# A change to a kernel

A Trainium2 kernel in raw Bass for eight cores. Each change is traced through the code before it is run; then its result is given, and at the end why.

## The inputs

From the reference program:

~~~python
kernel_name = 'mk_decoder_preln_d1_seqx_r4_9e0da5'
~~~

The reference program's inputs, by name, type and shape, before any split over the cores:

~~~text
x: float32 [32, 128, 256]
ctx_1024: float32 [32, 128, 256]
L0_attn_time_decay: float32 [256]
L0_attn_time_first: float32 [256]
L0_attn_time_mix_k: float32 [1, 1, 256]
L0_attn_time_mix_v: float32 [1, 1, 256]
L0_attn_time_mix_r: float32 [1, 1, 256]
L0_attn_W_key: float32 [256, 256]
L0_attn_W_value: float32 [256, 256]
L0_attn_W_receptance: float32 [256, 256]
L0_attn_W_output: float32 [256, 256]
L0_xattn_Wi: float32 [256, 256]
L0_xattn_bi: float32 [256]
L0_xattn_Wg: float32 [256, 256]
L0_xattn_bg: float32 [256]
L0_xattn_A: float32 [256, 256]
L0_xattn_Bm: float32 [256, 256]
L0_xattn_Wo: float32 [256, 256]
L0_xattn_bo: float32 [256]
L0_xattn_decay: float32 [1, 16, 1]
L0_ffn_w_gate: float32 [1024, 256]
L0_ffn_w_up: float32 [1024, 256]
L0_ffn_w_down: float32 [256, 1024]
~~~

## The kernel

This version passes the check below. Parts that the changes do not touch are left out, as marked.

~~~python
from collections import namedtuple
from contextlib import ExitStack
import concourse.bass as bass
from concourse import mybir
F32 = mybir.dt.float32
F16 = mybir.dt.float16
BF16 = mybir.dt.bfloat16
ALU = mybir.AluOpType
ACT = mybir.ActivationFunctionType
AX = mybir.AxisListType
CORES = 8
BATCH, T, D = 32, 128, 256
B = BATCH // CORES
INNER = 1024
P = 128
H = D // P
# ... lines 17 to 31 left out
TOKMAX = SMAX * B
Chunk = namedtuple("Chunk", "c p steps n first end seg set")
def make_chunks():
    out, t, seen = [], 0, {}
    for c, s in enumerate(STEPS):
        k = seen.get(s, 0)
        seen[s] = k + 1
        out.append(Chunk(c, c % 2, s, s * B, t, t + s, s + 1, (s, k % 2)))
        t += s
    return out
CHUNKS = make_chunks()
FIRST, SECOND, LAST = CHUNKS[0], CHUNKS[1], CHUNKS[-1]
SETS = sorted({s.set for s in CHUNKS})
# ... lines 45 to 58 left out
RING_STEPS = sorted([fill_step(j) for j in range(RING_READY, GROUPS)] + [keep_step(j) for j in range(GROUPS)]
                    + [s.end for s in CHUNKS[:-1]])
def ring_done(g):
    return 1 + RING_READY + sum(at <= g for at in RING_STEPS)
COLS = ["decay_rate", "first", "mix_k", "mix_v", "mix_r", "bi", "bg", "retain"]
def wait(eng, sem, value):
    if value > 0:
        eng.wait_ge(sem, value)
def run(step, start, pre, post, late, once, end):
    for piece, *part in start:
        piece(*part)
    for g in range(T):
        if step is not None:
            step(CHUNKS[[s.end > g for s in CHUNKS].index(True)], g)
# ... lines 73 to 75 left out
        for s in CHUNKS[:-1]:
            for at, piece, *part in (late if s.c == NCH - 2 else post):
                if s.end + at == g:
                    piece(s, *part)
        for s in CHUNKS[1:]:
# ... lines 81 to 83 left out
    for piece, *part in end:
# ... lines 85 to 93 left out
def decoder_layer(nc, x_d, ctx_d, cols_d, wk_d, wv_d, wr_d, wo_d, wi_d, wg_d, a_d, bm_d, wx_d,
                  bo_d, gate_d, up_d, down_d, out_d):
    with ExitStack() as ctx:
        def sb(name, shape, dt=F32):
            return ctx.enter_context(nc.sbuf_tensor(name, shape, dt))
        def sem(name):
            return ctx.enter_context(nc.semaphore(name))
        def sems(*names):
            return [sem(n) for n in names]
# ... lines 103 to 107 left out
        ps_a = bank("ps_a")
        ps_x = bank("ps_x")
        ps_f = bank("ps_f")
        ps_gu = pair(bank, "ps_gu")
        ps_ring = bank("ps_ring")
        cols = sb("cols", [P, len(COLS), H])
        wk, wv, wr, wo, wi, wg, wx = (sb(n, [P, H, D]) for n in ("wk", "wv", "wr", "wo", "wi", "wg", "wx"))
        w_now, w_before = ([sb(f"{n}{i}", [P, H, D]) for i in range(3)] for n in ("w_now", "w_before"))
        unmix = sb("unmix", [P, 3, H])
# ... lines 117 to 130 left out
        def seg_tile(name, s):
            return sb(f"{name}_{s[0]}_{s[1]}", [P, H, B, s[0] + 1])
        def step_tile(name, s):
            return sb(f"{name}_{s[0]}_{s[1]}", [P, H, B, s[0]])
        dec_seg = {n: sb(f"dec_seg{n}", [P, H, B, n + 1]) for n in sorted(set(STEPS))}
        kseg, vseg, oseg, aseg, bseg, bvseg, pseg, qseg = (
            {s: seg_tile(n, s) for s in SETS}
            for n in ("kseg", "vseg", "oseg", "aseg", "bseg", "bvseg", "pseg", "qseg"))
        taur1 = step_tile("taur1", FIRST.set)
        dif = [{s: step_tile(f"dif{i}", s) for s in SETS} for i in range(3)]
        taur, ratio, fp, fq, den, rec, num, numg = (
            {s: step_tile(n, s) for s in SETS} for n in ("taur", "ratio", "fp", "fq", "den", "rec", "num", "numg"))
        cin = sb("cin", [P, H, B, T])
        ret_dec = {n: sb(f"ret_dec{n}", [P, H, B, n + 1]) for n in sorted(set(STEPS))}
        cseg, rseg = ({s: seg_tile(n, s) for s in SETS} for n in ("cseg", "rseg"))
        xin = sb("xin", [P, NCH, D])
        x2bo = sb("x2bo", [P, NCH, D])
        xn1, x2, xn2, x3, xc3, ot = (pair(sb, n, [P, D]) for n in ("xn1", "x2", "xn2", "x3", "xc3", "ot"))
# ... lines 149 to 154 stand in the diff
        xqm, xqT = pair(sb, "xqm", [P, D], F16), pair(sb, "xqT", [P, H, P], BF16)
        am3, amc, ramc, qs, sgh, hsc = (pair(sb, n, [P, 1]) for n in ("am3", "amc", "ramc", "qs", "sgh", "hsc"))
        th = pair(sb, "th", [P, UW])
        eg = pair(sb, "eg", [P, UW])
        idle = sb("idle", [P, 1])
        eg_last = sb("eg_last", [P, UNITS, UW])
        hid, hqm = sb("hid", [P, INNER]), sb("hqm", [P, INNER], F16)
        amh, amax, rmax, qh = (sb(n, [P, w]) for n, w in (("amh", UNITS), ("amax", 1), ("rmax", 1), ("qh", 1)))
        hmax, dq = pair(sb, "hmax", [P, 1]), pair(sb, "dq", [P, 1])
        hqT = sb("hqT", [P, NK, P], BF16)
        ld_x = [sem(f"ld_x{c}") for c in range(NCH)]
        ld_small, ld_ctx, ld_bo = sems("ld_small", "ld_ctx", "ld_bo")
        stored = [sem(f"stored{c}") for c in range(NCH)]
        ld_w = {n: sem(f"ld_{n}") for n in ("wk", "wv", "wr", "wo", "wi", "wg", "a", "bm", "wx")}
        ld_ffn = sems("ld_gate", "ld_up", "ld_down")
        zeroed, s_const, s_ident16, s_exp_w, s_cols, s_wdec, s_seg = sems(
            "zeroed", "s_const", "s_ident16", "s_exp_w", "s_cols", "s_wdec", "s_seg")
        s_warm, s_retdec = sem("s_warm"), sem("s_retdec")
        s_sgh, s_hsc, s_dq = sems("s_sgh", "s_hsc", "s_dq")
        s_ab, s_prep, s_ahi, s_alo = sems("s_ab", "s_prep", "s_ahi", "s_alo")
        s_wsum, s_wtot, s_wmean, s_wscale, s_wround, s_wclip, s_wq = sems(
            "s_wsum", "s_wtot", "s_wmean", "s_wscale", "s_wround", "s_wclip", "s_wq")
# ... lines 177 to 182 stand in the diff
        s_dif = sems("s_dif_decay", "s_dif_key", "s_dif_bonus")
        s_kvr = sems("s_k", "s_v", "s_r")
        s_o, s_exp, s_q, s_p, s_bv, carried_o = sems("s_o", "s_exp", "s_q", "s_p", "s_bv", "carried_o")
        carried_q, carried_p, carried_r = sems("carried_q", "carried_p", "carried_r")
        s_fq, s_den, s_rec, s_fp, s_num, s_numg, s_y = sems("s_fq", "s_den", "s_rec", "s_fp", "s_num", "s_numg", "s_y")
        pe_att, s_x2, s_x2bo, pe_xn2T = sems("pe_att", "s_x2", "s_x2bo", "pe_xn2T")
        s_csq, s_retr, s_ret, pe_inp, s_inp, pe_gate, s_tau, s_ginp = sems(
            "s_csq", "s_retr", "s_ret", "pe_inp", "s_inp", "pe_gate", "s_tau", "s_ginp")
        s_hi, s_lo, pe_rec, s_state = sems("s_hi", "s_lo", "pe_rec", "s_state")
        s_ring = sem("s_ring")
        s_taur1, s_silu = sems("s_taur1", "s_silu")
        pe_wx, s_x3, s_am3, s_amc, s_ramc, s_qs, s_xqm, pe_xqT, s_xqT = sems(
            "pe_wx", "s_x3", "s_am3", "s_amc", "s_ramc", "s_qs", "s_xqm", "pe_xqT", "s_xqT")
        pe_gu, s_th, s_eg, s_h, s_amh, s_amax, s_hmax, s_rmax, s_qh = sems(
            "pe_gu", "s_th", "s_eg", "s_h", "s_amh", "s_amax", "s_hmax", "s_rmax", "s_qh")
        pe_hqT, pe_dn, s_out = sems("pe_hqT", "pe_dn", "s_out")
        HALVES = 2
        s_hq, s_hqT = ([sem(f"{n}{q}") for q in range(HALVES)] for n in ("s_hq", "s_hqT"))
        REC_PARTS = [0, 1, 2, 5, 8]
        def hb(t):
            return t.rearrange("p h b t -> p (h b) t")
        def flat(t):
            return t[:].rearrange("p h b t -> p (h b t)")
        def by_tb(t):
            return t.rearrange("p h b t -> p h t b")
        def tokens(t, s):
            return t[:, :, 0:s.n].rearrange("p h (t b) -> p h t b", b=B)
        def halves(ps, s):
            return ps[:, 0:H * s.n].rearrange("p (h n) -> p h n", h=H)
        def kvr_bank(s, i):
            return (ps_a, ps_f, ps_gu[0])[i] if s.c == 0 else ps_a
        def triples(first, n):
            a = first % RING * B * H * 3
            return ps_ring[:, a:a + n * B * H * 3].rearrange("p (b h i) -> p b h i", h=H, i=3)
        def spare_bank(g):
            return ps_rec[1 - CHUNKS[[s.end > g for s in CHUNKS].index(True)].p]
        def hidden_bank(s, u):
            return (*ps_gu, ps_a, ps_x)[u] if s is LAST else ps_gu[u % 2]
        def as_hbt(ps, s):
            return ps[:, 0:H * s.n].rearrange("p (h t b) -> p h b t", h=H, t=s.steps)
        def recs(chunks):
            return (len(REC_PARTS) - 1) * (chunks - 1) + 1 if chunks else 0
        def difference(eng, s, m):
            wait(eng, s_o, s.c + 1)
            before, now = hb(oseg[s.set][:, :, :, 0:s.steps]), hb(oseg[s.set][:, :, :, 1:s.seg])
            k = hb(kseg[s.set][:, :, :, 1:s.seg])
            a, b = ((before, now), (k, now), (before, k))[m]
            eng.tensor_tensor(hb(dif[m][s.set][:]), a, b, ALU.subtract).then_inc(s_dif[m], 1)
        def numerator(eng, s):
# ... lines 232 to 237 stand in the diff
            eng.tensor_tensor(tokens(yT[s.p], s), by_tb(numg[s.set][:]), by_tb(rec[s.set][:]),
                               ALU.mult).then_inc(s_y, 1)
        def normalise(eng, s, k, src, dst):
            n = s.n
            wait(eng, s_rs[k], s.c + 1)
            eng.tensor_scalar(dst, src, mv[k][s.p][0:n, 0:1], rs[k][s.p][0:n, 0:1], ALU.subtract, ALU.mult)\
                .then_inc(s_xn[k], 1)
        def norm1(eng, s):
            normalise(eng, s, 0, xin[0:s.n, s.c, :], xn1[s.p][0:s.n])
        def norm2(eng, s):
            normalise(eng, s, 1, x2[s.p][0:s.n], xn2[s.p][0:s.n])
        def gated_inp(eng, s):
            wait(eng, s_tau, s.c + 1)
            w = slice(0, s.n)
            eng.tensor_tensor(ginp[s.p][:, :, w], tau[s.p][:, :, w], inp[s.p][:, :, w], ALU.mult).then_inc(s_ginp, 1)
        def centre3(eng, s):
            wait(eng, s_mv[2], s.c + 1)
            eng.tensor_scalar(xc3[s.p][0:s.n], x3[s.p][0:s.n], mv[2][s.p][0:s.n, 0:1], None, ALU.subtract)\
                .then_inc(s_xn[2], 1)
        block = ctx.enter_context(nc.Block())
        @block.sync
        def _(sp):
            def load_x(s):
                sp.dma_start(xin[0:s.n, s.c, :], x_d[s.first * B:s.end * B]).then_inc(ld_x[s.c], 16)
            def weight(name, t, src):
# ... lines 263 to 272 stand in the diff
            weight("bm", ab, bm_d)
            sp.dma_start(bo[:], bo_d).then_inc(ld_bo, 16)
            weight("wi", wi, wi_d)
            weight("wg", wg, wg_d)
            for m, src in enumerate((gate_d, up_d, down_d)):
                sp.dma_start(w_in[:, m, :], src).then_inc(ld_ffn[m], 16)
            weight("wx", wx, wx_d)
            for s in CHUNKS[2:]:
                load_x(s)
            for s in CHUNKS:
                sp.wait_ge(s_out, s.c + 1)
                sp.dma_start(out_d[s.first * B:s.end * B], ot[s.p][0:s.n, :]).then_inc(stored[s.c], 16)
            for s in CHUNKS:
                sp.wait_ge(stored[s.c], 16)
        @block.gpsimd
        def _(pool):
# ... lines 289 to 294 left out
            pool.memset(xnT[:, :, 0:B], 0.0)
            first = CHUNKS[0].set
            pool.memset(kseg[first][:, :, :, 0:1], NEG)
            pool.memset(bseg[first][:, :, :, 0:1], 0.0)
            pool.memset(bvseg[first][:, :, :, 0:1], 0.0)
# ... lines 300 to 308 left out
            pool.tensor_scalar(ident16[:], ident[:], 1.0, 0.0, ALU.mult, ALU.add).then_inc(s_ident16, 1)
            def on_pool(piece):
                return lambda s, *part: piece(pool, s, *part)
            def denominator(s):
                wait(pool, s_fq, s.c + 1)
                pool.tensor_scalar(hb(den[s.set][:]), hb(fq[s.set][:]), 2.0, 2.0, ALU.mult, ALU.add).then_inc(s_den, 1)
            def rstd(s, k):
                n = s.n
                wait(pool, s_mv[k], s.c + 1)
                pool.tensor_tensor(ve[k][s.p][0:n], mv[k][s.p][0:n, 1:2], eps[0:n], ALU.add).then_inc(s_ve[k], 1)
                wait(pool, s_ve[k], s.c + 1)
                pool.tensor_tensor(rs[k][s.p][0:n], ve[k][s.p][0:n], nhalf[0:n], ALU.pow).then_inc(s_rs[k], 1)
            def gate_scales(s):
# ... lines 322 to 325 left out
                pool.tensor_scalar(sgh[p][0:n], amc[p][0:n], w_127[0:n, 0:1], 2.0 if s is LAST else 1.0, ALU.mult,
                                   ALU.mult).then_inc(s_sgh, 1)
                wait(pool, s_sgh, s.c + 1)
                pool.tensor_scalar(hsc[p][0:n], amc[p][0:n], w_127[0:n, 1:2],
                                   1.0 if s is LAST else sgh[p][0:n, 0:1], ALU.mult, ALU.mult).then_inc(s_hsc, 1)
# ... lines 331 to 336 left out
            def mix_weights_r(now):
                if now:
                    pool.wait_ge(ld_small, 16)
                    pool.wait_ge(ld_w["wr"], 16)
                else:
                    pool.wait_ge(s_unmix, 1)
                dst, done = (w_now[2], s_w_now[2]) if now else (w_before[2], s_w_before[2])
                for h in range(H):
                    share = cols[:, 4, h:h + 1] if now else unmix[:, 2, h:h + 1]
                    last = pool.tensor_scalar(dst[:, h], wr[:, h], share, 0.0, ALU.mult, ALU.add)
                last.then_inc(done, 1)
            def carry(s, t_from, t_to, ready, done):
                if s.c + 1 == NCH:
                    return
                wait(pool, ready, s.c + 1)
                pool.tensor_copy(hb(t_to[CHUNKS[s.c + 1].set][:, :, :, 0:1]),
                                 hb(t_from[s.set][:, :, :, s.steps:s.seg])).then_inc(done, 1)
# ... lines 354 to 361 stand in the diff
                pool.tensor_tensor(hb(numg[s.set][:]), hb(taur1[:]), hb(num[s.set][:]), ALU.mult).then_inc(s_numg, 1)
            def residual_bias(s):
                if s.c == 0:
                    pool.wait_ge(ld_bo, 16)
                wait(pool, s_x2, s.c + 1)
                pool.tensor_tensor(x2bo[0:s.n, s.c], x2[s.p][0:s.n], bo[0:s.n], ALU.add).then_inc(s_x2bo, 1)
            def ternary(m, j):
                pool.wait_ge(s_wclip, WPIECES * m + j + 1)
                w = slice(j * WP, (j + 1) * WP)
# ... lines 371 to 377 stand in the diff
            ], pre=[
                (-49, rstd, 0), (-30, on_pool(difference), 0), (-29, on_pool(difference), 1),
                (-28, on_pool(difference), 2), (-25, weigh), (-25, denominator), (-21, on_pool(numerator)),
                (-18, on_pool(quotient)), (-13, rstd, 1), (-5, carry, pseg, bvseg, s_p, carried_p), (-4, residual_bias),
                (-3, carry, qseg, bseg, s_q, carried_q), (-3, carry, oseg, kseg, s_o, carried_o),
                (-3, carry, rseg, cseg, s_retr, carried_r),
                (-3, on_pool(gated_inp)),
            ], post=[(5, on_pool(centre3)), (6, rstd, 2), (9, gate_scales), (32, down_scale)],
                late=[(5, on_pool(centre3)), (6, rstd, 2), (9, gate_scales), (26, down_scale)],
                once=[(4, residual_bias, FIRST)]
                + weight_pieces(ternary, TERNARY_AT),
# ... lines 389 to 394 stand in the diff
            def step(s, g):
                k = g - s.first
                wait(act, pe_rec, g + 1)
                if g == 0 or g in RING_STEPS:
                    act.wait_ge(s_ring, ring_done(g))
                if g == T - 1:
                    state = states[s.p][:, :, k * B:(k + 1) * B]
                else:
                    state = triples(g + 1, 1)[:, :, :, 2].rearrange("p b h -> p h b")
                act.activation(state, halves(ps_rec[s.p], s)[:, :, k * B:(k + 1) * B], ACT.Tanh,
                               scale=1.0 / PRE_SCALE).then_inc(s_state, 1)
            def mix_weights_now(i):
                act.wait_ge(ld_w[("wk", "wv")[i]], 16)
                for h in range(H):
                    last = act.activation(w_now[i][:, h], (wk, wv)[i][:, h], ACT.Copy, scale=cols[:, 2 + i, h:h + 1])
                last.then_inc(s_w_now[i], 1)
            def denominator(s):
                wait(act, s_fq, s.c + 1)
                act.activation(den[s.set][:], fq[s.set][:], ACT.Copy, scale=2.0, bias=2.0).then_inc(s_den, 1)
            def square_ctx(s):
                if s.c == 0:
                    act.wait_ge(ld_ctx, 16)
                act.activation(hb(cseg[s.set][:, :, :, 1:s.seg]), hb(cin[:, :, :, s.first:s.end]), ACT.Square)\
# ... lines 418 to 423 stand in the diff
                wait(act, pe_kvr[0], s.c + 1)
                act.activation(kseg[s.set][:, :, :, 1:s.seg], as_hbt(kvr_bank(s, 0), s), ACT.Copy).then_inc(s_kvr[0], 1)
            def evac_v(s):
                wait(act, pe_kvr[1], s.c + 1)
                act.activation(vseg[s.set][:, :, :, 1:s.seg], as_hbt(kvr_bank(s, 1), s), ACT.Copy).then_inc(s_kvr[1], 1)
            def evac_r(s):
                wait(act, pe_kvr[2], s.c + 1)
                act.activation(taur[s.set][:], as_hbt(kvr_bank(s, 2), s), ACT.Tanh, scale=0.5).then_inc(s_kvr[2], 1)
            def one_more(s):
                wait(act, s_kvr[2], s.c + 1)
                act.activation(taur1[:], taur[s.set][:], ACT.Copy, bias=1.0).then_inc(s_taur1, 1)
            def exp_decay(s):
# ... lines 436 to 438 left out
                for h in range(H):
                    last = act.activation(aseg[s.set][:, h, :, 1:s.seg], dif[0][s.set][:, h], ACT.Exp,
                                          bias=wdec[:, h:h + 1])
                last.then_inc(s_exp, 1)
            def exp_key(s):
                wait(act, s_dif[1], s.c + 1)
                act.activation(hb(bseg[s.set][:, :, :, 1:s.seg]), hb(dif[1][s.set][:]), ACT.Exp).then_inc(s_exp, 1)
            def exp_bonus(s):
                wait(act, s_dif[2], s.c + 1)
                for h in range(H):
                    last = act.activation(ratio[s.set][:, h], dif[2][s.set][:, h], ACT.Exp, bias=nfirst[:, h:h + 1])
                last.then_inc(s_exp, 1)
            def evac_inp(s):
                wait(act, pe_inp, s.c + 1)
                for h in range(H):
                    last = act.activation(inp[s.p][:, h, 0:s.n], halves(ps_x, s)[:, h], ACT.Identity,
                                          bias=cols[:, 5, h:h + 1])
                last.then_inc(s_inp, 1)
            def evac_gate(s):
                wait(act, pe_gate, s.c + 1)
                for h in range(H):
                    last = act.activation(tau[s.p][:, h, 0:s.n], halves(ps_x, s)[:, h], ACT.Tanh,
# ... lines 461 to 477 left out
            def evac_xq(s):
                wait(act, pe_xqT, s.c + 1)
                act.activation(xqT[s.p][:, :, 0:s.n], halves(ps_f, s), ACT.Identity, bias=nmagic16[:, 0:1])\
# ... lines 481 to 498 left out
                wait(act, pe_hqT, HALVES * (s.c - 1) + q + 1)
                w = slice(q * INNER // HALVES, (q + 1) * INNER // HALVES)
                act.activation(hqm[0:s.n, w], hid[0:s.n, w], ACT.Identity, scale=qh[0:s.n, 0:1],
                               bias=magic16[0:s.n, 0:1]).then_inc(s_hq[q], 1)
            def evac_hq(s, q):
                k = NK // HALVES
                wait(act, pe_hqT, HALVES * s.c + q + 1)
                wait(act, pe_dn, s.c)
                act.activation(hqT[:, k * q:k * (q + 1), 0:s.n],
# ... lines 508 to 515 stand in the diff
            ], pre=[
                (-47, evac_norm), (-33, evac_k), (-20, square_ctx), (-29, exp_decay), (-28, exp_key), (-27, exp_bonus), (-26, evac_v),
                (-21, evac_r), (-7, evac_inp), (-4, evac_gate),
            ], post=[
                (9, quantise_x), (11, evac_xq), (14, silu_tanh, 0), (15, silu_tanh, 1), (19, silu_tanh, 2),
                (26, silu_tanh, 3),
                (32, quantise_h, 0), (33, quantise_h, 1), (34, evac_hq, 0), (39, evac_hq, 1),
            ], late=[
                (9, quantise_x), (11, evac_xq), (14, silu_tanh, 0), (15, silu_tanh, 1), (19, silu_tanh, 2),
                (20, silu_tanh, 3), (26, quantise_h, 0), (27, quantise_h, 1), (28, evac_hq, 0), (29, evac_hq, 1),
            ], once=weight_pieces(weight_sum, SUM_AT, SUM_SCALAR) + weight_pieces(round_weights, ROUND_AT), end=[
# ... lines 527 to 529 left out
        def _(dve):
# ... lines 531 to 540 left out
            def step(s, g):
# ... lines 542 to 545 left out
                dve.scalar_tensor_tensor(out=gs_hi[q][:, :, :, 2],
                                         in0=tau[s.p][:, :, k * B:(k + 1) * B].rearrange("p h b -> p b h"), scalar=1.0,
                                         in1=triples(g, 1)[:, :, :, 2], op0=ALU.add, op1=ALU.mult).then_inc(s_hi, 1)
# ... lines 549 to 553 left out
            def fill(j):
                g = GROUP * j
                s = CHUNKS[[s.end > g for s in CHUNKS].index(True)]
                k = (g - s.first) * B
# ... lines 558 to 560 left out
                dve.tensor_scalar(triples(g, GROUP)[:, :, :, 1].rearrange("p b h -> p h b"),
                                  tau[s.p][:, :, k:k + GROUP * B], 1.0, None, ALU.add).then_inc(s_ring, 1)
            def keep(first, last):
                s = CHUNKS[[s.end >= first for s in CHUNKS].index(True)]
                n = last - first + 1
                k = (first - 1 - s.first) * B
                dve.tensor_copy(states[s.p][:, :, k:k + n * B],
                                triples(first, n)[:, :, :, 2].rearrange("p b h -> p h b")).then_inc(s_ring, 1)
            def keep_group(j):
                g = GROUP * j
                keep(g + (g in [0] + [s.end for s in CHUNKS]), g + GROUP - 1)
            def constants():
# ... lines 573 to 575 left out
                dve.tensor_scalar(nfirst[:], cols[:, 1, :], -1.0, None, ALU.mult)
                dve.tensor_scalar(bgh[:], cols[:, 6, :], 0.5, None, ALU.mult)
                dve.tensor_scalar(wdec[:], wdec[:], -1.0, None, ALU.mult).then_inc(s_wdec, 1)
                dve.wait_ge(s_wdec, 1)
                for n in dec_seg:
                    for h in range(H):
                        dve.tensor_scalar(dec_seg[n][:, h, :, 1:], dec_seg[n][:, h, :, 1:], wdec[:, h:h + 1], None,
                                          ALU.add)
                    last = dve.memset(dec_seg[n][:, :, :, 0:1], NEG)
                last.then_inc(s_seg, 1)
            def retention_decay():
                dve.wait_ge(s_retdec, len(ret_dec))
                for n in ret_dec:
                    for h in range(H):
                        last = dve.tensor_scalar(ret_dec[n][:, h, :, 1:], ret_dec[n][:, h, :, 1:], cols[:, 7, h:h + 1],
                                                 None, ALU.add)
                last.then_inc(s_seg, 1)
            def retention(s):
# ... lines 594 to 597 left out
                dve.tensor_tensor_scan(flat(rseg[s.set]), flat(ret_dec[s.steps]), flat(cseg[s.set]), 0.0,
                                       ALU.mult, ALU.add).then_inc(s_retr, 1)
            def recurrence_weights(part):
                if part == 0:
                    dve.wait_ge(ld_w["a"], 16)
                    dve.wait_ge(ld_w["bm"], 16)
                    dve.scalar_tensor_tensor(out=ab[:], in0=a32[:], scalar=0.5, in1=ab[:], op0=ALU.mult, op1=ALU.add)\
# ... lines 605 to 616 left out
            def weight_sum(m, j):
                dve.wait_ge(ld_ffn[m], 16)
                dve.tensor_reduce(w_sum[:, m, j:j + 1], w_in[:, m, j * WP:(j + 1) * WP], AX.X, ALU.add,
                                  apply_absolute_value=True).then_inc(s_wsum_vector, 1)
            def weight_totals(m0, m1):
                dve.wait_ge(s_wsum, len([m for m, _ in SUM_START + SUM_SCALAR if m < m1]))
                dve.wait_ge(s_wsum_vector, len([m for m, _ in SUM_VECTOR if m < m1]))
                dve.tensor_reduce(w_tot[:, m0:m1], w_sum[:, m0:m1, :], AX.X, ALU.add).then_inc(s_wpart, 1)
            def weight_scales(m0, m1):
                k = 1 if m0 == 0 else 2
                dve.wait_ge(s_wtot, k)
                dve.tensor_scalar(w_mean[:, m0:m1], ps_gu[0][:, m0:m1], 1.0 / (INNER * D), Q_MIN, ALU.mult, ALU.max)\
# ... lines 629 to 638 left out
            def stats(s, k, src):
                n = s.n
                dve.bn_stats(st[k][s.p][0:n], src).then_inc(s_st[k], 1)
                wait(dve, s_st[k], s.c + 1)
                dve.bn_aggr(mv[k][s.p][0:n], st[k][s.p][0:n]).then_inc(s_mv[k], 1)
            def on_dve(piece):
                return lambda s: piece(dve, s)
            def stats1(s):
                wait(dve, ld_x[s.c], 16)
                stats(s, 0, xin[0:s.n, s.c, :])
# ... lines 649 to 654 stand in the diff
                for h in range(H):
                    last = dve.tensor_scalar(w_before[i][:, h], (wk, wv)[i][:, h], unmix[:, i, h:h + 1], None, ALU.mult)
                last.then_inc(s_w_before[i], 1)
            def scan_max(s):
                if s.c == 0:
                    dve.wait_ge(s_seg, 3)
                wait(dve, s_kvr[0], s.c + 1)
                wait(dve, carried_o, s.c)
                dve.tensor_tensor_scan(flat(oseg[s.set]), flat(dec_seg[s.steps]), flat(kseg[s.set]), 0.0,
                                       ALU.add, ALU.max).then_inc(s_o, 1)
            def scan_q(s):
                wait(dve, s_exp, 3 * s.c + 2)
                wait(dve, carried_q, s.c)
                dve.tensor_tensor_scan(flat(qseg[s.set]), flat(aseg[s.set]), flat(bseg[s.set]), 0.0,
                                       ALU.mult, ALU.add).then_inc(s_q, 1)
            def scan_p(s):
                wait(dve, s_bv, s.c + 1)
                wait(dve, carried_p, s.c)
                dve.tensor_tensor_scan(flat(pseg[s.set]), flat(aseg[s.set]), flat(bvseg[s.set]), 0.0,
                                       ALU.mult, ALU.add).then_inc(s_p, 1)
            def bonus_q(s):
                wait(dve, s_exp, 3 * s.c + 3)
                wait(dve, s_q, s.c + 1)
                dve.scalar_tensor_tensor(out=hb(fq[s.set][:]), in0=hb(ratio[s.set][:]), scalar=RATIO_MAX,
                                         in1=hb(qseg[s.set][:, :, :, 0:s.steps]), op0=ALU.min, op1=ALU.mult)\
                    .then_inc(s_fq, 1)
            def bonus_p(s):
                wait(dve, s_p, s.c + 1)
                dve.scalar_tensor_tensor(out=hb(fp[s.set][:]), in0=hb(ratio[s.set][:]), scalar=RATIO_MAX,
                                         in1=hb(pseg[s.set][:, :, :, 0:s.steps]), op0=ALU.min, op1=ALU.mult)\
                    .then_inc(s_fp, 1)
            def reciprocal(s, j):
                wait(dve, s_den, s.c + 1)
                a, b = REC_PARTS[j:j + 2] if s.c else (REC_PARTS[0], REC_PARTS[-1])
                w = slice(*(H * B * s.steps * i // REC_PARTS[-1] for i in (a, b)))
                dve.reciprocal(flat(rec[s.set])[:, w], flat(den[s.set])[:, w])\
                    .then_inc(s_rec, 1)
            def gate_y(s):
                wait(dve, s_kvr[2], s.c + 1)
                wait(dve, s_num, s.c + 1)
                dve.scalar_tensor_tensor(out=hb(numg[s.set][:]), in0=hb(taur[s.set][:]), scalar=1.0,
                                         in1=hb(num[s.set][:]), op0=ALU.add, op1=ALU.mult).then_inc(s_numg, 1)
            def residual1(s):
                wait(dve, pe_att, s.c + 1)
                wait(dve, s_x2bo, s.c - 1)
                dve.tensor_tensor(x2[s.p][0:s.n], xin[0:s.n, s.c, :], ps_x[0:s.n, 0:D], ALU.add).then_inc(s_x2, 1)
# ... lines 701 to 703 left out
            def retained(s):
                wait(dve, pe_xn2T, s.c + 1)
                wait(dve, s_retr, s.c + 1)
                dve.tensor_tensor(tokens(ret[s.p], s),
                                  ps_x[:, 0:H * s.n].rearrange("p (h t b) -> p h t b", h=H, b=B),
                                  by_tb(rseg[s.set][:, :, :, 1:s.seg]), ALU.mult).then_inc(s_ret, 1)
            def residual2(s):
                wait(dve, pe_wx, s.c + 1)
                wait(dve, s_x2bo, s.c + 1)
                dve.tensor_tensor(x3[s.p][0:s.n], ps_f[0:s.n, 0:D], x2bo[0:s.n, s.c], ALU.add).then_inc(s_x3, 1)
# ... lines 714 to 731 left out
            def quantise_x(s):
                wait(dve, s_qs, s.c + 1)
                dve.tensor_scalar(xqm[s.p][0:s.n], xc3[s.p][0:s.n], qs[s.p][0:s.n, 0:1], MAGIC16, ALU.mult, ALU.add)\
                    .then_inc(s_xqm, 1)
            def gate_silu(s, u):
                wait(dve, s_th, UNITS * s.c + u + 1)
                wait(dve, s_h, UNITS * s.c + u - 1)
                dve.scalar_tensor_tensor(out=eg[u % 2][0:s.n], in0=th[u % 2][0:s.n], scalar=1.0,
                                         in1=hidden_bank(s, u)[0:s.n, 0:UW], op0=ALU.add, op1=ALU.mult)\
# ... lines 741 to 771 left out
            def residual3(s):
# ... lines 773 to 776 left out
                dve.scalar_tensor_tensor(out=ot[s.p][0:s.n], in0=ps_x[0:s.n, 0:D], scalar=dq[s.p][0:s.n, 0:1],
                                         in1=x3[s.p][0:s.n], op0=ALU.mult, op1=ALU.add).then_inc(s_out, 1)
            def quantise_h1(s):
                q = HALVES - 1
                wait(dve, s_qh, s.c + 1)
                wait(dve, pe_hqT, HALVES * s.c)
                w = slice(q * INNER // HALVES, (q + 1) * INNER // HALVES)
                dve.tensor_scalar(hqm[0:s.n, w], hid[0:s.n, w], qh[0:s.n, 0:1], MAGIC16, ALU.mult, ALU.add)\
                    .then_inc(s_hq[q], 1)
            def evac_hq1(s):
                q, k = HALVES - 1, NK // HALVES
                wait(dve, pe_hqT, HALVES * (s.c + 1))
                wait(dve, pe_dn, s.c)
                dve.tensor_scalar(hqT[:, k * q:k * (q + 1), 0:s.n],
# ... lines 791 to 800 stand in the diff
                (fill, 0),
            ], pre=[
                (-50, stats1), (-48, on_dve(norm1)), (-31, scan_max), (-26, scan_q), (-25, bonus_q), (-23, scan_p),
                (-23, reciprocal, 0), (-22, bonus_p), (-22, reciprocal, 1), (-21, reciprocal, 2),
                (-20, reciprocal, 3), (-19, gate_y), (-17, retention),
                (-15, residual1), (-14, stats2), (-12, on_dve(norm2)), (-10, retained),
            ], post=[
                (2, residual2), (3, stats3), (7, absmax3), (8, scales3),
                (16, gate_silu, 0), (17, hidden, 0), (19, gate_silu, 1), (19, hidden_max, 0), (20, hidden, 1),
                (21, hidden_max, 1), (21, gate_silu, 2), (22, hidden, 2), (23, hidden_max, 2), (28, gate_silu, 3),
# ... lines 811 to 816 left out
            ], once=[
# ... lines 818 to 821 left out
                + [(s.end, keep, s.end, s.end) for s in CHUNKS[:-1]]
                + weight_pieces(weight_sum, SUM_AT_VECTOR, SUM_VECTOR) + weight_pieces(clip_weights, CLIP_AT), end=[
# ... lines 824 to 829 left out
        def _(pe):
            pe.wait_ge(s_warm, 1)
            def keep_warm(n, spare=ps_rec[1], add=False):
                for a in range(0, n, WARM_N):
                    w = min(WARM_N, n - a)
                    pe.matmul(spare[:, 0:w], warm[:, 0:P], warm[:, 0:w], start=not add, stop=True,
                              skip_group_check=add)
            pe.wait_ge(s_ident16, 1)
            def step(s, g):
# ... lines 839 to 841 left out
                def out(m):
                    return ps_rec[s.p][:, m * s.n + k * B:m * s.n + (k + 1) * B]
# ... lines 844 to 846 left out
                for m in range(H):
                    for k2 in range(H):
                        for w in (a_hi, a_lo):
                            pe.matmul(out(m), w[:, k2, m * P:(m + 1) * P], gs_hi[q][:, :, k2, 2], start=False,
                                      stop=False, skip_group_check=True)
                wait(pe, s_lo, g)
                for m in range(H):
                    for k2 in range(H):
                        last = pe.matmul(out(m), a_hi[:, k2, m * P:(m + 1) * P], gs_lo[q][:, :, k2, 2], start=False,
                                         stop=(k2 == H - 1), skip_group_check=True)
                last.then_inc(pe_rec, 1)
            def transposes(dst, src, s):
                for h in range(H):
                    last = pe.transpose(dst[:, h * s.n:(h + 1) * s.n], src[0:s.n, h * P:(h + 1) * P],
                                        ident[0:s.n, 0:s.n])
                return last
            def project(dst, w, src, s, m):
                for k in range(H):
                    last = pe.matmul(halves(dst, s)[:, m], w[:, k, m * P:(m + 1) * P], src[:, k, 0:s.n],
                                     start=(k == 0), stop=(k == H - 1))
                return last
            def project_tokens(dst, w, src, s, k):
                return pe.matmul(dst[0:s.n, 0:D], src[:, k, 0:s.n], w[:, k, :], start=(k == 0), stop=(k == H - 1))
            def norm1_T(s):
# ... lines 871 to 879 stand in the diff
                w = (w_before if before else w_now)[i]
                a = s.first * B + (0 if before else B)
                for k in range(H):
                    last = pe.matmul(kvr_bank(s, i)[:, m * s.n:(m + 1) * s.n], w[:, k, m * P:(m + 1) * P],
                                     xnT[:, k, a:a + s.n], start=(not before and k == 0), stop=(before and k == H - 1))
                if m == H - 1 and before:
                    last.then_inc(pe_kvr[i], 1)
            def att_out(s, k):
                if k == 0:
                    if s.c == 0:
                        pe.wait_ge(ld_w["wo"], 16)
# ... lines 891 to 894 left out
                last = project_tokens(ps_x, wo, yT[s.p], s, k)
                if k == H - 1:
                    last.then_inc(pe_att, 1)
            def norm2_T(s):
                wait(pe, s_xn[1], s.c + 1)
                transposes(ps_x, xn2[s.p], s).then_inc(pe_xn2T, 1)
            def inp_mm(s, m):
                if m == 0:
                    if s.c == 0:
                        pe.wait_ge(ld_w["wi"], 16)
                    wait(pe, s_ret, s.c + 1)
                last = project(ps_x, wi, ret[s.p], s, m)
                if m == H - 1:
                    last.then_inc(pe_inp, 1)
            def gate_mm(s, m):
                if m == 0:
                    if s.c == 0:
                        pe.wait_ge(ld_w["wg"], 16)
                    wait(pe, s_inp, s.c + 1)
                last = project(ps_x, wg, inp[s.p], s, m)
                if m == H - 1:
                    last.then_inc(pe_gate, 1)
            def preactivation(s, gated, m):
                if m == 0:
# ... lines 919 to 922 left out
                    else:
                        wait(pe, s_state, CHUNKS[s.c - 1].first)
                w, src = ((ab, inp), (an, ginp))[gated]
                for k in range(H):
                    last = pe.matmul(halves(ps_rec[s.p], s)[:, m], w[:, k, m * P:(m + 1) * P], src[s.p][:, k, 0:s.n],
                                     start=(not gated and m == 0 and k == 0), stop=False, skip_group_check=True)
                if s is FIRST and gated and m == H - 1:
                    last.then_inc(pe_rec, 1)
            def state_out(s, k):
                if k == 0:
                    if s.c == 0:
                        pe.wait_ge(ld_w["wx"], 16)
                    if s is LAST:
                        pe.wait_ge(s_state, T)
                    pe.wait_ge(s_ring, ring_done(s.end))
                    wait(pe, s_xqT, s.c)
                last = project_tokens(ps_f, wx, states[s.p], s, k)
                if k == H - 1:
                    last.then_inc(pe_wx, 1)
            def weight_total(m0, m1):
                pe.wait_ge(s_wpart, 1 if m0 == 0 else 2)
                pe.matmul(ps_gu[0][:, m0:m1], ones[:], w_tot[:, m0:m1], start=True, stop=True).then_inc(s_wtot, 1)
            def xq_T(s):
                wait(pe, s_xqm, s.c + 1)
                for h in range(H):
                    last = pe.matmul(ps_f[:, h * s.n:(h + 1) * s.n], xqm[s.p][0:s.n, h * P:(h + 1) * P],
                                     ident16[0:s.n, 0:s.n], start=True, stop=True)
                last.then_inc(pe_xqT, 1)
            def gate_up(s, u):
# ... lines 952 to 958 left out
                elif s is not LAST:
# ... lines 960 to 966 left out
            def hidden_T(s, q):
                wait(pe, s_hq[q], s.c + 1)
                for k in range(NK // HALVES):
                    c = q * NK // HALVES + k
                    last = pe.matmul(ps_gu[q][:, k * s.n:(k + 1) * s.n], hqm[0:s.n, c * P:(c + 1) * P],
                                     ident16[0:s.n, 0:s.n], start=True, stop=True)
                last.then_inc(pe_hqT, 1)
            def down(s, q):
                if q == 0:
# ... lines 976 to 978 left out
                    if s is LAST:
                        wait(pe, s_h, UNITS * NCH)
                wait(pe, s_hqT[q], s.c + 1)
                for k in range(q * NK // HALVES, (q + 1) * NK // HALVES):
                    last = pe.matmul(ps_x[0:s.n, 0:D], hqT[:, k, 0:s.n], w_q[:, 2, k * D:(k + 1) * D],
# ... lines 984 to 1005 left out
            def all_kvr(s, i):
                return [(kvr, s, i, m, before) for m in range(H) for before in (False, True)]
# ... lines 1008 to 1010 left out
                       down: INNER // HALVES // P * D}
            placed = [(s.first + at, columns[piece]) for s in CHUNKS[1:] for at, piece, *_ in pre]
            placed += [(s.end + at, columns[piece]) for s in CHUNKS[:-1]
                       for at, piece, *_ in (late if s.c == NCH - 2 else post)]
            weight_sums = [(14, weight_total, 0, 2), (17, weight_total, 2, 3)]
            placed += [(at, columns[piece]) for at, piece, *_ in weight_sums]
            once = list(weight_sums)
            for g in range(T):
                missing = BUSY - sum(n for at, n in placed if at == g)
                if missing > 0:
# ... lines 1021 to 1027 stand in the diff
                (inp_mm, FIRST, 1), (keep_warm, WARM_N), (gate_mm, FIRST, 0), (gate_mm, FIRST, 1),
                (preactivation, FIRST, 0, 0), (preactivation, FIRST, 0, 1),
                (preactivation, FIRST, 1, 0), (preactivation, FIRST, 1, 1),
            ], pre=pre, post=post, late=late, once=once, end=[
                (state_out, LAST, 0), (state_out, LAST, 1), (keep_warm, 12 * WARM_N, ps_rec[0]), (xq_T, LAST),
                (keep_warm, 2 * WARM_N, ps_rec[0]), (gate_up, LAST, 0), (gate_up, LAST, 1), (gate_up, LAST, 2), (gate_up, LAST, 3),
                (keep_warm, 19 * WARM_N, ps_rec[0]), (hidden_T, LAST, 0), (hidden_T, LAST, 1), (keep_warm, 2 * WARM_N, ps_rec[0]),
                (down, LAST, 0), (down, LAST, 1)])
def kernel(**inputs):
    import numpy as np
# ... lines 1038 to 1045 left out
    cols = [get[a_ + "time_decay"], get[a_ + "time_first"], get[a_ + "time_mix_k"], get[a_ + "time_mix_v"],
            get[a_ + "time_mix_r"], get[x_ + "bi"], get[x_ + "bg"],
            np.repeat(get[x_ + "decay"].reshape(-1), D // get[x_ + "decay"].size)]
    shared = {
        "cols": np.stack([half_cols(c.reshape(-1)) for c in cols], axis=1),
        "wk": by_rows(get[a_ + "W_key"]), "wv": by_rows(get[a_ + "W_value"]),
# ... lines 1052 to 1060 left out
    for core in range(CORES):
        mine = slice(core * B, (core + 1) * B)
        feeds.append({
            "in_x": np.ascontiguousarray(get["x"][mine].transpose(1, 0, 2).reshape(T * B, D)),
            "in_ctx": np.ascontiguousarray(get["ctx_1024"][mine].reshape(B, T, H, P).transpose(3, 2, 0, 1)),
            **shared})
    nc = bacc.Bacc("TRN2", target_bir_lowering=False, num_devices=CORES)
    names = ["x", "ctx", "cols", "wk", "wv", "wr", "wo", "wi", "wg", "a", "bm", "wx", "bo", "gate", "up", "down"]
    args = [nc.dram_tensor(f"in_{n}", feeds[0][f"in_{n}"].shape, F32, kind="ExternalInput").ap() for n in names]
    out = nc.dram_tensor("out", (T * B, D), F32, kind="ExternalOutput").ap()
    decoder_layer(nc, *args, out)
    r = run_bass_kernel_spmd(nc, feeds, core_ids=list(range(CORES)))
    y = [r.results[c]["out"].reshape(T, B, D).transpose(1, 0, 2) for c in range(CORES)]
    return np.concatenate(y, axis=0)
~~~

## The check

Each version is built for the chip and then run in the instruction-level simulator with its race detector on. The run must end, and the outputs must be finite and agree with the reference within bounds. A version can fail by a data race, a semaphore race, a deadlock, NaN or inf, wrong values, a read of memory that it has not written, or a refusal by the build. The simulator fills memory that was never written with NaN and refuses most reads of bytes that still belong to an earlier tile.

## Change 1, to the kernel above

~~~diff
--- before.py
+++ after.py
@@ -149,6 +149,7 @@
         st, mv, ve, rs = ([pair(sb, f"{n}{k}", [P, w]) for k in range(3)]
                           for n, w in (("st", 6), ("mv", 2), ("ve", 1), ("rs", 1)))
         xnT = sb("xnT", [P, H, B + T * B])
+        xk_now, xkT = (sb(n, [P, H, FIRST.n]) for n in ("xk_now", "xkT"))
         yT, ret, inp, tau, ginp = (pair(sb, n, [P, H, TOKMAX]) for n in ("yT", "ret", "inp", "tau", "ginp"))
         states = pair(sb, "states", [P, H, TOKMAX])
         gs_hi, gs_lo = pair(sb, "gs_hi", [P, B, H, 3], F16), pair(sb, "gs_lo", [P, B, H, 3], F16)
@@ -177,6 +178,7 @@
         s_wpart, s_wsum_vector = sems("s_wpart", "s_wsum_vector")
         s_st, s_mv, s_ve, s_rs, s_xn = ([sem(f"{n}{k}") for k in range(3)]
                                         for n in ("s_st", "s_mv", "s_ve", "s_rs", "s_xn"))
+        s_xk_now, s_xkT, s_xnT_half = sems("s_xk_now", "s_xkT", "s_xnT_half")
         pe_xnT, s_xnT, s_unmix = sems("pe_xnT", "s_xnT", "s_unmix")
         s_w_now, s_w_before = ([sem(f"{n}_{i}") for i in "kvr"] for n in ("s_w_now", "s_w_before"))
         pe_kvr = sems("pe_k", "pe_v", "pe_r")
@@ -232,6 +234,9 @@
             wait(eng, s_fp, s.c + 1)
             eng.tensor_tensor(hb(num[s.set][:]), hb(fp[s.set][:]), hb(vseg[s.set][:, :, :, 1:s.seg]),
                                ALU.add).then_inc(s_num, 1)
+        def weighted(eng, s):
+            eng.tensor_tensor(hb(bvseg[s.set][:, :, :, 1:s.seg]), hb(bseg[s.set][:, :, :, 1:s.seg]),
+                              hb(vseg[s.set][:, :, :, 1:s.seg]), ALU.mult).then_inc(s_bv, 1)
         def quotient(eng, s):
             wait(eng, s_numg, s.c + 1)
             wait(eng, s_rec, recs(s.c + 1))
@@ -263,10 +268,9 @@
                 sp.dma_start(t[:], src).then_inc(ld_w[name], 16)
             load_x(CHUNKS[0])
             sp.dma_start(cols[:], cols_d).then_inc(ld_small, 16)
-            weight("wk", wk, wk_d)
             weight("wv", wv, wv_d)
+            load_x(CHUNKS[1])
             weight("wr", wr, wr_d)
-            load_x(CHUNKS[1])
             sp.dma_start(cin[:], ctx_d).then_inc(ld_ctx, 16)
             weight("wo", wo, wo_d)
             weight("a", a32, a_d)
@@ -354,8 +358,7 @@
             def weigh(s):
                 wait(pool, s_exp, 3 * s.c + 2)
                 wait(pool, s_kvr[1], s.c + 1)
-                pool.tensor_tensor(hb(bvseg[s.set][:, :, :, 1:s.seg]), hb(bseg[s.set][:, :, :, 1:s.seg]),
-                                   hb(vseg[s.set][:, :, :, 1:s.seg]), ALU.mult).then_inc(s_bv, 1)
+                weighted(pool, s)
             def gate_y(s):
                 wait(pool, s_taur1, s.c + 1)
                 wait(pool, s_num, s.c + 1)
@@ -371,7 +374,7 @@
                 pool.tensor_scalar(w_q[:, m, w], w_in[:, m, w], -MAGIC, 1.0, ALU.add, ALU.mult).then_inc(s_wq, 1)
             run(None, start=[
                 (rstd, FIRST, 0), (mix_weights_r, True), (mix_weights_r, False), (rstd, SECOND, 0),
-                (weigh, FIRST), (numerator, pool, FIRST), (gate_y, FIRST),
+                (numerator, pool, FIRST), (gate_y, FIRST),
                 (carry, FIRST, oseg, kseg, s_o, carried_o), (carry, FIRST, qseg, bseg, s_q, carried_q),
                 (carry, FIRST, pseg, bvseg, s_p, carried_p), (rstd, FIRST, 1),
                 (carry, FIRST, rseg, cseg, s_retr, carried_r),
@@ -389,6 +392,7 @@
                 end=[(rstd, LAST, 2), (gate_scales, LAST), (down_scale, LAST)])
         @block.scalar
         def _(act):
+            act.dma_start(wk[:], wk_d).then_inc(ld_w["wk"], 16)
             act.wait_ge(ld_small, 16)
             act.activation(wdec[:], cols[:, 0, :], ACT.Exp).then_inc(s_exp_w, 1)
             act.wait_ge(s_ident16, 1)
@@ -418,6 +422,10 @@
                     .then_inc(s_csq, 1)
             def evac_norm(s):
                 wait(act, pe_xnT, s.c + 1)
+                if s is FIRST:
+                    act.activation(xnT[:, 0, B:B + s.end * B], halves(ps_a, s)[:, 0], ACT.Copy).then_inc(s_xnT_half, 1)
+                    act.activation(xnT[:, 1, B:B + s.end * B], halves(ps_a, s)[:, 1], ACT.Copy).then_inc(s_xnT, 1)
+                    return
                 act.activation(xnT[:, :, B + s.first * B:B + s.end * B], halves(ps_a, s), ACT.Copy)\
                     .then_inc(s_xnT, 1)
             def evac_k(s):
@@ -508,8 +516,8 @@
                                ps_gu[q][:, 0:k * s.n].rearrange("p (k n) -> p k n", k=k),
                                ACT.Identity, bias=nmagic16[:, 0:1]).then_inc(s_hqT[q], 1)
             run(step, start=[
-                (mix_weights_now, 0), (evac_norm, FIRST), (mix_weights_now, 1), (evac_k, FIRST),
-                (exp_decay, FIRST), (evac_v, FIRST), (exp_key, FIRST), (exp_bonus, FIRST), (denominator, FIRST),
+                (evac_norm, FIRST), (mix_weights_now, 1), (mix_weights_now, 0), (evac_k, FIRST),
+                (exp_decay, FIRST), (exp_key, FIRST), (exp_bonus, FIRST), (evac_v, FIRST), (denominator, FIRST),
                 (evac_norm, SECOND), (evac_r, FIRST), (one_more, FIRST), (square_ctx, FIRST),
             ] + [(weight_sum, *mj) for mj in SUM_START] + [
                 (evac_k, SECOND), (evac_inp, FIRST), (evac_gate, FIRST),
@@ -649,6 +657,22 @@
             def unmixed():
                 dve.wait_ge(ld_small, 16)
                 dve.tensor_scalar(unmix[:], cols[:, 2:5, :], -1.0, 1.0, ALU.mult, ALU.add).then_inc(s_unmix, 1)
+            def keys_now(s):
+                wait(dve, pe_xnT, s.c + 1)
+                for h in range(H):
+                    last = dve.tensor_scalar(xk_now[:, h], halves(ps_a, s)[:, h], cols[:, 2, h:h + 1], None, ALU.mult)
+                last.then_inc(s_xk_now, 1)
+            def mix_keys(s):
+                dve.wait_ge(s_unmix, 1)
+                dve.wait_ge(s_xk_now, 1)
+                for h in range(H):
+                    dve.wait_ge((s_xnT_half, s_xnT)[h], 1)
+                    dve.scalar_tensor_tensor(out=xkT[:, h], in0=xnT[:, h, 0:s.n], scalar=unmix[:, 0, h:h + 1],
+                                             in1=xk_now[:, h], op0=ALU.mult, op1=ALU.add).then_inc(s_xkT, 1)
+            def weigh(s):
+                wait(dve, s_exp, 3 * s.c + 2)
+                wait(dve, s_kvr[1], s.c + 1)
+                weighted(dve, s)
             def mix_weights_before(i):
                 dve.wait_ge(s_unmix, 1)
                 dve.wait_ge(ld_w[("wk", "wv")[i]], 16)
@@ -791,10 +815,12 @@
                                   ps_gu[q][:, 0:k * s.n].rearrange("p (k n) -> p k n", k=k), -MAGIC16, None, ALU.add)\
                     .then_inc(s_hqT[q], 1)
             run(step, start=[
-                (stats1, FIRST), (unmixed,), (norm1, dve, FIRST), (mix_weights_before, 0), (constants,),
-                (mix_weights_before, 1), (retention_decay,), (stats1, SECOND), (scan_max, FIRST),
+                (stats1, FIRST), (unmixed,), (norm1, dve, FIRST), (constants,),
+                (keys_now, FIRST), (mix_keys, FIRST), (mix_weights_before, 1), (mix_weights_before, 0),
+                (retention_decay,), (stats1, SECOND), (scan_max, FIRST),
                 (difference, dve, FIRST, 0), (difference, dve, FIRST, 1), (difference, dve, FIRST, 2),
-                (norm1, dve, SECOND), (scan_q, FIRST), (bonus_q, FIRST), (scan_p, FIRST), (bonus_p, FIRST),
+                (norm1, dve, SECOND), (scan_q, FIRST), (bonus_q, FIRST), (weigh, FIRST), (scan_p, FIRST),
+                (bonus_p, FIRST),
                 (reciprocal, FIRST, 0), (quotient, dve, FIRST), (retention, FIRST), (residual1, FIRST),
                 (stats2, FIRST), (norm2, dve, FIRST), (retained, FIRST), (recurrence_weights, 0),
                 (recurrence_weights, 1), (recurrence_weights, 2), (recurrence_weights, 3), (gated_inp, dve, FIRST),
@@ -871,9 +897,18 @@
                 wait(pe, s_xn[0], s.c + 1)
                 wait(pe, *((s_kvr[0], 1) if s is SECOND else (s_kvr[2], s.c)))
                 transposes(ps_a, xn1[s.p], s).then_inc(pe_xnT, 1)
+            def mixed_keys(s, k):
+                if k == 0:
+                    pe.wait_ge(ld_w["wk"], 16)
+                wait(pe, s_xkT, k + 1)
+                for m in range(H):
+                    last = pe.matmul(halves(kvr_bank(s, 0), s)[:, m], wk[:, k, m * P:(m + 1) * P], xkT[:, k],
+                                     start=(k == 0 and m == 0), stop=(k == H - 1), skip_group_check=True)
+                if k == H - 1:
+                    last.then_inc(pe_kvr[0], 1)
             def kvr(s, i, m, before):
                 if m == 0 and not before:
-                    if s.c == 0:
+                    if s.c == (i == 0):
                         pe.wait_ge(s_w_now[i], 1)
                         pe.wait_ge(s_w_before[i], 1)
                     wait(pe, *((s_xnT, s.c + 1), (s_kvr[0], s.c + 1), (s_kvr[1], s.c + 1))[i if s.c else 0])
@@ -1021,7 +1056,7 @@
                     once.append((g, keep_warm, missing, spare_bank(g),
                                  any(s.first - 5 <= g < s.first for s in CHUNKS[1:])))
             run(step, start=[(norm1_T, FIRST)]
-                + all_kvr(FIRST, 0) + all_kvr(FIRST, 1) + all_kvr(FIRST, 2)
+                + [(mixed_keys, FIRST, 0), (mixed_keys, FIRST, 1)] + all_kvr(FIRST, 1) + all_kvr(FIRST, 2)
                 + [(norm1_T, SECOND), (keep_warm, 2 * WARM_N)] + all_kvr(SECOND, 0)
                 + [(keep_warm, 4 * WARM_N), (att_out, FIRST, 0), (att_out, FIRST, 1),
                 (keep_warm, 6 * WARM_N), (norm2_T, FIRST), (keep_warm, 2 * WARM_N), (inp_mm, FIRST, 0),
~~~

### Trace

**Step 1. Hunks in order.**
- SBUF: `xk_now`, `xkT`, each `[P, H, FIRST.n]` F32.
- Semaphores: `s_xk_now`, `s_xkT`, `s_xnT_half`.
- `weighted(eng, s)`: shared body writing `bvseg`, incrementing `s_bv`.
- SP queue: `wk` load removed, `load_x(CHUNKS[1])` put ahead of `wr`.
- Pool: `weigh` calls `weighted`; `(weigh, FIRST)` leaves the start list.
- ACT: issues the `wk` DMA; `evac_norm` for FIRST splits into two activations from `ps_a` to `xnT`; start list reordered.
- DVE: `keys_now` (`ps_a` to `xk_now`), `mix_keys` (`xnT`, `xk_now` to `xkT`), `weigh`; start list reordered.
- PE: `mixed_keys` (`wk`, `xkT` to `ps_a`) replaces `all_kvr(FIRST, 0)`; the weight waits in `kvr` move to `s.c == (i == 0)`.

**Step 2. New SBUF tiles.** Each costs `H * FIRST.n * 4` = 8·`FIRST.n` bytes per partition. `FIRST.n` is at most 128, so the growth is at most 2 KiB in all. The total cannot be formed because allocations are left out.

**Step 3. The `wk` load.** `act.dma_start(wk[:], wk_d).then_inc(ld_w["wk"], 16)` is the only remaining writer of `wk`. Its readers are `mix_weights_now(0)` (waits `ld_w` 16 on ACT), `mix_weights_before(0)` (waits on DVE) and `mixed_keys` (`pe.wait_ge(ld_w["wk"], 16)` at k = 0). All three are covered. The `load_x` move keeps its own semaphore `ld_x[1]`, which `stats1` awaits.

**Step 4. `weigh` for FIRST on DVE.** It waits `s_exp` ≥ 2 and `s_kvr[1]` ≥ 1. ACT now runs `exp_decay`, `exp_key`, `exp_bonus`, `evac_v`. Can `exp_bonus` block `evac_v` for ever? It needs `s_dif[2]`, raised by `(difference, dve, FIRST, 2)`, which precedes `weigh` on DVE. `evac_v` needs `pe_kvr[1]`, and PE needs `s_w_now[1]` and `s_w_before[1]`, both raised earlier on ACT and DVE. No cycle.

**Step 5. `s_bv` with two incrementing engines.** DVE raises it to 1; `scan_p` for FIRST waits on 1. Could Pool's `weigh(SECOND)` supply that 1? It needs `s_exp` ≥ 5, hence the key exponentials of SECOND, hence `s_dif[1]` = 2, hence `s_o` = 2. `scan_max(SECOND)` stands after `scan_p(FIRST)` in the DVE list, so the wait is already over. No semaphore race here.

**Step 6. Column 0 of `bvseg[first]` and `xnT[:, :, 0:B]`.** Both are written by Pool memsets. Pool's former `weigh` gave a later `s_bv` signal; now DVE reads on its own. DVE has waited `s_rs[0]` ≥ 1 in `norm1`, from a Pool `rstd` issued after those memsets. The Trainium skill calls the GpSimd queue strict FIFO but says consecutive Pool instructions do not synchronise the cores; each core, however, takes its own share in sequence, and an instruction completes when all eight are done. A completed `rstd` on 16-partition shares therefore follows the memsets on every core it uses. Idle cores also answer in sequence. Covered.

**Step 7. Arithmetic.** `xk_now` = now·mix_k (`cols` index 2); `unmix[:, 0]` = 1 − mix_k; `xkT` = before·unmix + xk_now. The token shift is B columns: `xnT[:, h, 0:s.n]` against `B:B+n`. For `mixed_keys`, (k,m) = (0,0) has `start=True` and clears the bank's bits; (0,1) lands on clear bits and overwrites; (1,0) and (1,1) add. The values come out right if the order holds.

**Step 8. `kvr` waits.** For (c=0, i=1), `0 == False` is true, so the weights are awaited; likewise i=2. For (c=1, i=0), `1 == True` holds, so SECOND awaits `s_w_now[0]` and `s_w_before[0]`. (c=0, i=0) is no longer run. `pe_kvr[0]` still gets one increment per chunk.

**Step 9. Two readers of `ps_a`.** `keys_now` waits only `pe_xnT` ≥ 1, and `evac_norm(FIRST)` waits only `pe_xnT` ≥ 1. Is there any edge between these DVE and ACT reads? None is printed: the DVE ones read `halves(ps_a, s)[:, h]` while ACT reads the same bank on the same partitions. The skill page on PSUM counts two engines on one bank × quadrant as a collision, reads against reads included. Whether the simulator's detector counts two reads is not shown, so this alone does not decide.

**Step 10. The first write back into `ps_a`.** `kvr_bank(FIRST, 0)` is `(ps_a, ps_f, ps_gu[0])[0]` = `ps_a`, the bank being evacuated. Trip k = 0 of `mixed_keys` waits `ld_w["wk"]` 16 and `wait(pe, s_xkT, 1)`. What does `s_xkT` = 1 prove? In `mix_keys` at h = 0 DVE awaited `s_unmix` 1, `s_xk_now` 1 and `(s_xnT_half, s_xnT)[0]`, that is `s_xnT_half` ≥ 1. So `keys_now` has read both halves, and ACT has finished its first activation, `halves(ps_a, s)[:, 0]`.

ACT's second activation reads `halves(ps_a, s)[:, 1]`, columns n to 2n, and signals `s_xnT`. Nothing at k = 0 awaits `s_xnT`. Yet k = 0 runs `for m in range(H)`, and m = 1 writes `halves(ps_a, s)[:, 1]`: the very columns ACT may still be reading.

**Step 11. Is that pair ordered elsewhere?** The `s_xnT` wait on DVE sits at h = 1, after the first `s_xkT` increment; PE meets it only through `s_xkT` ≥ 2 at k = 1. The `s_xnT` wait in `kvr` comes after `mixed_keys`. Before it PE has, beside its opening waits on `s_warm` and `s_ident16`, only `norm1_T(FIRST)`, which produced the data, and `ld_w["wk"]`, a DMA issued at the head of ACT's queue, whose completion proves nothing about a later activation. The removed `all_kvr(FIRST, 0)` held `s_xnT` ≥ 1 at its first trip, so the old code waited for the whole evacuation. The m = 0 matmul also touches the same bank while ACT may be reading.

On a real schedule the second activation may usually finish while DVE does its h = 0 multiply-add, but that is timing, not a semaphore edge.

**Step 12. Remaining places.** `norm1_T(SECOND)` waits `s_kvr[0]` ≥ 1, which follows `pe_kvr[0]` and so both k trips; it is safe. `quotient` and the carries keep their waits. DVE's start list has `keys_now` after `norm1`, which feeds PE, so no deadlock arises.

**Step 13. Weighing.** No deadlock, wrong index or unwritten read was found. The fault is the unordered write-after-read on `ps_a` between PE's k = 0 matmuls and ACT's second `evac_norm` activation, preceded by the unordered ACT and DVE reads of the same bank. A race detector working from semaphore order should report it before any value is compared. The expectation is a data race; the remaining doubt is a detector that needs actual overlap in time.

Verdict before the run: it fails with a data race (chance of passing: 12 in 100).

### Result

The version failed with a data race.

~~~text
PsumBankConflict: PSUM bank conflict (core 0): Activation READ(ps_a) and the earlier DVE READ(ps_a) both use PSUM bank 2, partitions 0-31, and nothing orders them: the earlier instruction is DVE instruction #19 and engine Activation is only synchronized with DVE instructions through #11.
Prior Instruction I-966 : DVE TensorScalarPtr out=[dt.float32@xk_now_set+128:[[256, 128], [1, 128]]] in=[dt.float32@ps_a_set+128:[[512, 128], [1, 128]], dt.float32@cols_set+5:[[16, 128], [1, 1]]] op0=AluOpType.mult reverse0=False op1=AluOpType.bypass reverse1=False apply_transpose=False is_tensor_scalar_addr=False is_scalar_tensor_tensor=False is_tensor_tensor_scan=False negate_second_output=False  update:S[s_xk_now]++1
Current Instruction I-339 : ACT Activation wait:S[pe_xnT]>=1 out=[dt.float32@xnT_set+4:[[1032, 128], [1, 128]]] in=[dt.float32@ps_a_set:[[512, 128], [1, 128]], 0, 1, 0] func=ActivationFunctionType.Copy  update:S[s_xnT_half]++1
~~~

## Trying a fix

Step 9 names the reported pair: DVE instruction #19 is the h = 1 read of `keys_now`, and ACT's first `evac_norm` read of `ps_a` knows DVE only through #11. Bank 2 needs one reader at a time. Steps 10 and 11 name PE's early write, mended too.

~~~diff
--- before.py
+++ after.py
@@ -424,4 +424,5 @@
                 wait(act, pe_xnT, s.c + 1)
                 if s is FIRST:
+                    act.wait_ge(s_xk_now, 1)
                     act.activation(xnT[:, 0, B:B + s.end * B], halves(ps_a, s)[:, 0], ACT.Copy).then_inc(s_xnT_half, 1)
                     act.activation(xnT[:, 1, B:B + s.end * B], halves(ps_a, s)[:, 1], ACT.Copy).then_inc(s_xnT, 1)
@@ -901,4 +902,5 @@
                 if k == 0:
                     pe.wait_ge(ld_w["wk"], 16)
+                    pe.wait_ge(s_xnT, 1)
                 wait(pe, s_xkT, k + 1)
                 for m in range(H):
~~~

`s_xk_now` places both ACT reads after both DVE reads, and `s_xnT` at k = 0 places PE's first write after ACT. The half-by-half `mix_keys` stays. `keys_now` needs `pe_xnT`, not `evac_norm`, so no printed cycle appears; left-out waits in `constants` are a small risk. SECOND's `s_xnT` increment follows PE's wait. A hidden fault in the reordered start lists remains possible, but passing is likelier. Chance of passing: 84 in 100.

The patched version passed the check.

The pass confirms that the patched order satisfies this check, with no cycle through `constants`; no run tested the `pe.wait_ge(s_xnT, 1)` hunk alone, and the version was not run on a chip. The patch cures the fault. It gives up the overlap of both engines' `ps_a` reads and of PE's k = 0 matmuls with ACT's second evacuation. Waiting for `s_xnT` in `keys_now` would also order both pairs.

## Why change 1 failed

Two engines on one PSUM bank and quadrant must be ordered, reads included, even at disjoint columns; the rule is in the Trainium skill's PSUM page and in the message. A shared wait on the producer, `pe_xnT`, orders neither reader against the other. Before the change ACT alone read FIRST's transposes in `ps_a`, and PE's first write back waited for `s_xnT`.

A chip would be harmed if the reads overlap: that page measured ScalarE-read with VectorE-read raising the collision error, with the colliding readers mostly getting wrong data.

The trace in hindsight. Step 9 held the reported pair, but step 13 made PE's write of step 10 the deciding fault.

Step 9 is false in "this alone does not decide": the read pair alone produced the message. Step 13 is false in making the PE write the fault, only "preceded by" the reads: the reads were what stopped the run.

The result settles both doubts: reads count, and the detector goes by ordering ("nothing orders them"), not overlap in time.

The second fault, PE's k = 0 write against ACT's second read of `ps_a`, follows from the code; no message shows it. The patched version orders it with the `s_xnT` wait. The bound of step 2 is met exactly: the step of 256 elements in the message gives 1024 bytes per partition for each new tile, 2 KiB together.

To carry over. When a change gives a PSUM tile a second reading engine, look for a semaphore between the two readers, since on one bank and quadrant two reads conflict even at disjoint columns; a shared wait on the producer orders neither against the other.
